# A change to a kernel

A Trainium2 kernel in raw Bass. Each change is traced through the code before it is run; then its result is given, and at the end why.

## The inputs

The reference program's inputs, by name, type and shape:

~~~text
L0_attn_x: float32 [4, 512, 256]
L0_attn_W_K: float32 [16, 128, 256]
L0_attn_W_Q: float32 [16, 128, 256]
L0_attn_W_V: float32 [16, 128, 256]
L0_attn_W_O: float32 [256, 2048]
L0_ffn_down_w: float32 [256, 128]
L0_ffn_down_b: float32 [128]
L0_ffn_up_w: float32 [128, 256]
L0_ffn_up_b: float32 [256]
L0_ffn_router_w: float32 [256, 8]
L0_ffn_router_b: float32 [8]
L0_ffn_shared_w1: float32 [128, 128]
L0_ffn_shared_b1: float32 [128]
L0_ffn_shared_w2: float32 [128, 128]
L0_ffn_shared_b2: float32 [128]
L0_ffn_core_w: float32 [256, 256]
L0_ffn_core_b: float32 [256]
L0_ffn_e0_w1: float32 [128, 128]
L0_ffn_e0_b1: float32 [128]
L0_ffn_e0_w2: float32 [128, 128]
L0_ffn_e0_b2: float32 [128]
L0_ffn_e1_w1: float32 [128, 256]
L0_ffn_e1_b1: float32 [256]
L0_ffn_e1_w2: float32 [256, 128]
L0_ffn_e1_b2: float32 [128]
L0_ffn_e2_w1: float32 [128, 384]
L0_ffn_e2_b1: float32 [384]
L0_ffn_e2_w2: float32 [384, 128]
L0_ffn_e2_b2: float32 [128]
L0_ffn_e3_w1: float32 [128, 512]
L0_ffn_e3_b1: float32 [512]
L0_ffn_e3_w2: float32 [512, 128]
L0_ffn_e3_b2: float32 [128]
L0_ffn_e4_w1: float32 [128, 128]
L0_ffn_e4_b1: float32 [128]
L0_ffn_e4_w2: float32 [128, 128]
L0_ffn_e4_b2: float32 [128]
L0_ffn_e5_w1: float32 [128, 256]
L0_ffn_e5_b1: float32 [256]
L0_ffn_e5_w2: float32 [256, 128]
L0_ffn_e5_b2: float32 [128]
L0_ffn_e6_w1: float32 [128, 384]
L0_ffn_e6_b1: float32 [384]
L0_ffn_e6_w2: float32 [384, 128]
L0_ffn_e6_b2: float32 [128]
L0_ffn_e7_w1: float32 [128, 512]
L0_ffn_e7_b1: float32 [512]
L0_ffn_e7_w2: float32 [512, 128]
L0_ffn_e7_b2: float32 [128]
L0_c: float32 [4, 256]
L0_wmod: float32 [256, 1536]
~~~

## The kernel

This version passes the check below. Parts that the changes do not touch are left out, as marked.

~~~python
from contextlib import ExitStack
import concourse.bass as bass
from concourse import mybir
F32 = mybir.dt.float32
F32R = mybir.dt.float32r
U32 = mybir.dt.uint32
ALU = mybir.AluOpType
ACT = mybir.ActivationFunctionType
AX = mybir.AxisListType
B, S, D, H, DH = 4, 512, 256, 16, 128
NU = B * H
NG = 4
# ... lines 13 to 18 stand in the diff
F_END = 3856
W2_END = NC * 128
C_ID, C_MASK, C_EXM, C_IOTA, C_COST, C_RB, C_ONE, C_END = 0, 128, 640, 800, 808, 816, 824, 832
B_DOWN, B_SH1, B_B1, B_SH2, B_END = 0, 1, 2, 22, 23
P_OFF = [0, 128, 384, 768]
S_AT = [(1, 0), (2, 256), (1, 128), (0, 0)]
S_ORDER = [(1, [0, 2]), (0, [3]), (2, [1])]
T_OFF = [0, 512, 1024, 896]
T_AT = [0, 0, 0, 384]
T_COLS = {0: (0, 512), 1: (512, 1024), 2: (1024, 1280)}
T_ORDER = [(2, [2]), (1, [1, 3]), (0, [0])]
# ... lines 30 to 55 stand in the diff
        if i + 2 < NU:
            plan += [("q", i + 2), ("k", i + 2)]
        if i + 1 < NU:
# ... lines 59 to 116 stand in the diff
    for ev in plan:
        if ev[0] in MISC:
# ... lines 119 to 129 left out
    for ev in plan:
        if ev[0] in ("h", "h2"):
            wo_before[ev] = sum(1 for w in plan[:plan.index(ev)] if w[0] == "wo")
    with ExitStack() as ctx:
        def sb(name, cols, dt=F32, parts=128):
            return ctx.enter_context(nc.sbuf_tensor(name, [parts, cols], dt))
        def sem(name):
            return ctx.enter_context(nc.semaphore(name))
        hh, hl = sb("hh", 4096, F32R), sb("hl", 4096, F32R)
        W = [sb("W0", 8192, F32R), sb("W1", 8192, F32R)]
        X = sb("X", 4096)
        tmp = sb("tmp", 1024)
        fb = sb("fb", 1024)
        stage = sb("stage", 2048)
        cc = sb("cc", C_END)
        gab = sb("gab", 2048)
        bc = sb("bc", B_END)
# ... lines 147 to 153 stand in the diff
        nb = sb("nb", 4)
# ... lines 155 to 160 stand in the diff
        g0z = sb("g0z", 320, F32R)
        with ExitStack() as att:
# ... lines 163 to 168 left out
            PB = sa("PB", 1280)
        Gr = sb("Gr", 4096, F32R)
# ... lines 171 to 185 stand in the diff
        mf, mh, me = sem("mf"), sem("mh"), sem("me")
        s_S, s_M, s_E, s_N, s_T = (sem(n) for n in ("s_S", "s_M", "s_E", "s_N", "s_T"))
        s_ph, s_pl = sem("s_ph"), sem("s_pl")
        s_v, s_a, s_mh = sem("s_v"), sem("s_a"), sem("s_mh")
        s_ve, s_r0, s_xn = sem("s_ve"), sem("s_r0"), sem("s_xn")
# ... lines 191 to 197 stand in the diff
        s_fin, s_out = sem("s_fin"), sem("s_out")
        def bank(ev):
            return M[use[ev] % 3]
        def hT(b, k):
            s = slice(b * 1024 + k * 512, b * 1024 + k * 512 + 512)
            return hh[:, s], hl[:, s]
# ... lines 204 to 212 left out
            return ur[:, o:o + 512], ur[:, o + 512:o + 1024]
        def gx_at(t, k):
# ... lines 215 to 221 stand in the diff
            o = (n % 4) * 1024
            return Gr[:, o:o + 512], Gr[:, o + 512:o + 1024]
# ... lines 224 to 248 left out
        def _(sp):
            def load(n):
                src, _, _, w = piece(n)
                sp.dma_start(stage[:, (n % 2) * 1024:(n % 2) * 1024 + w], src).then_inc(s_st[n % 2], 16)
# ... lines 253 to 271 stand in the diff
                    sp.wait_ge(me, use[ev] + 1)
                    sp.dma_start(scw[8 * t:8 * t + 8, :], wT(t)).then_inc(s_ws[t], 16)
# ... lines 274 to 283 left out
                elif ev[0] == "up" and ev[2] == 1:
                    t = ev[1]
                    sp.wait_ge(s_fin, 2 * t + 2)
                    sp.dma_start(out[:, t * 1024:t * 1024 + 1024],
                                 X[:, t * 1024:t * 1024 + 1024]).then_inc(s_out, 16)
            sp.wait_ge(s_out, 16 * B)
# ... lines 290 to 296 stand in the diff
            ln_no = 0
            pool_chain = 0
# ... lines 299 to 309 stand in the diff
                    pool.wait_ge(s_gd, 32)
                    flat = scr.rearrange("(o a) b n -> o (a b n)", o=1)
                    pool.dma_start(gab[:], flat.broadcast_to([128, 2048])).then_inc(s_g, 16)
                if ev[0] == "acc" and ev[2] > 0:
                    _, t, e = ev
                    i = 8 * t + e - 1
                    pool.wait_ge(s_ac, acc_no[(t, e)] + 1)
# ... lines 317 to 323 stand in the diff
                    pool.wait_ge(s_wh, n + 1)
                    pool.tensor_tensor(lo, stage[:, (n % 2) * 1024:(n % 2) * 1024 + w], hi.bitcast(F32),
                                       ALU.subtract).then_inc(s_wl, 1)
                if ev[0] == "wo":
                    _, p, c2 = ev
                    a = unit(2 * p)[1] * 1024 + c2 * 512
                    pool.wait_ge(me, use[ev] + 1)
                    if p:
# ... lines 332 to 346 stand in the diff
                    g = gab[:, 1024 + t * 256:1280 + t * 256].rearrange("p (a n) -> p a n", a=1)
                    y = X[:, t * 1024 + c * 512:t * 1024 + c * 512 + 512].rearrange("p (a n) -> p a n", a=2)
                    pool.wait_ge(me, use[ev] + 1)
                    pool.tensor_tensor(f, f, g.broadcast_to([128, 2, 256]), ALU.mult).then_inc(s_a, 1)
                    pool_chain += 1
                    pool.wait_ge(s_a, pool_chain)
                    pool.tensor_tensor(y, y, f, ALU.add).then_inc(s_fin, 1)
        @block.scalar
# ... lines 355 to 367 stand in the diff
                    act.wait_ge(s_st[n % 2], 16 * (n // 2 + 1))
                    if piece_after(n):
                        act.wait_ge(mf, use[piece_after(n)] + 1)
                    act.copy(wt(slot, a, w)[0], stage[:, (n % 2) * 1024:(n % 2) * 1024 + w]).then_inc(s_wh, 1)
# ... lines 372 to 380 left out
                elif kind in ("q", "k", "v", "z"):
# ... lines 382 to 384 left out
                    elif kind == "k":
                        dst = qk[:, 1024:1536]
                    elif kind == "v":
                        o = (ev[1] % 2) * 1024 + ev[2] * 512
                        dst = vh[:, o:o + 512]
# ... lines 390 to 429 stand in the diff
                                   bias=bc[:, B_DOWN:B_DOWN + 1]).then_inc(s_v, 1)
# ... lines 431 to 446 stand in the diff
                    bias = bc[:, B_SH1:B_SH1 + 1] if j == 0 else bc[:, B_B1 + j - 1:B_B1 + j]
                    act.wait_ge(s_f1, n + 1)
                    act.wait_ge(s_gl, n - 1) if n >= 2 else None
                    act.activation(G32[:, (n % 2) * 512:(n % 2) * 512 + 512], PS[n % 3][:], ACT.Gelu,
                                   bias=bias).then_inc(s_v, 1)
                    act.activation(Gs(n)[0], PS[n % 3][:], ACT.Gelu, bias=bias).then_inc(s_gh, 1)
        @block.tensor
        def _(pe):
            def mm3(o, lhs, rhs, start, stop, **kw):
                pe.matmul(o, lhs[0], rhs[0], start=start, stop=False, **kw)
                pe.matmul(o, lhs[0], rhs[1], start=False, stop=False, **kw)
                return pe.matmul(o, lhs[1], rhs[0], start=False, stop=stop, **kw)
            ln_no = 0
            for ev in plan:
# ... lines 461 to 466 left out
                if kind == "mod":
                    pe.wait_ge(s_wm, 16)
                    pe.wait_ge(s_sil, 2)
                    wm = PB[:, 0:1024].rearrange("p (k n) -> p k n", k=2)
                    sl = sil[:, 16:24].rearrange("p (k n) -> p k n", k=2)
                    for n in range(4):
                        for k in range(2):
# ... lines 474 to 490 stand in the diff
                        pe.wait_ge(s_xn, ln_no + 1)
                        ln_no += 1
                    if m == 0:
                        pe.wait_ge(s_c, 16)
# ... lines 495 to 497 left out
                    ins.then_inc(mf, 1)
                elif kind in ("q", "k"):
                    g, b, h = unit(ev[1])
# ... lines 501 to 507 stand in the diff
                    ins.then_inc(mf, 1)
# ... lines 509 to 515 stand in the diff
                                      wt(g % 2, 2048 + 512 * k + 128 * h, 256), k == 0, k == 1)
                    ins.then_inc(mf, 1)
                elif kind == "S":
# ... lines 519 to 525 stand in the diff
                        if u > 0:
                            pe.wait_ge(s_E, 3 * u - 3 + n + 1)
# ... lines 528 to 545 left out
                elif kind == "z":
# ... lines 547 to 556 left out
                    ins.then_inc(mf, 1)
                elif kind == "wo":
# ... lines 559 to 565 stand in the diff
                            ins = mm3(o[:, 256 * c:256 * c + 256], lane(zs(h), 256 * c2 + 128 * c, 128),
                                      wt(g % 2, 3072 + 256 * h, 256), n == 0, n == 1)
# ... lines 568 to 574 stand in the diff
                            l, r = hTc(b, k, c), wt(0, F_RT + 8 * k, 8)
                            ins = mm3(o[:, 8 * c:8 * c + 8], l, r, k == 0, k == 1)
# ... lines 577 to 583 stand in the diff
                    ins.then_inc(mf, 1)
# ... lines 585 to 595 left out
                elif kind == "w2":
                    n = ev[1]
                    t, j = divmod(n, NC + 1)
                    X_ = acc_no[EXP_OF(n)]
                    first, last = first_chunk[EXP_OF(n)] == n, last_chunk[EXP_OF(n)] == n
# ... lines 601 to 608 stand in the diff
                    ins = mm3(PT[X_ % 2][:], w, Gs(n), first, last)
# ... lines 610 to 628 stand in the diff
                    for c in range(4):
                        ins = pe.matmul(o[0:8, 128 * c:128 * c + 128], wg[:, 32 * t + 8 * c:32 * t + 8 * c + 8],
                                        ident, start=True, stop=True)
                    ins.then_inc(mf, 1)
                elif kind == "D":
# ... lines 634 to 640 stand in the diff
                    pe.wait_ge(s_oc, t + 1)
                    pe.wait_ge(s_xl, 2 * t + 2)
# ... lines 643 to 652 left out
        def _(v):
            chain = [0]
            s_l = ctx.enter_context(nc.semaphore("s_l"))
            def link(ins):
                chain[0] += 1
                ins.then_inc(s_l, 1)
# ... lines 659 to 665 stand in the diff
                for c in range(parts):
# ... lines 667 to 717 stand in the diff
                    _, b, k = ev
                    o = 0 if kind == "h" else 16
                    hi, lo = hT(b, k)
# ... lines 721 to 769 left out
                elif kind == "wo":
# ... lines 771 to 778 left out
                    if p == 0:
                        v.wait_ge(s_g, 16)
                    ga = gab[:, b * 256:b * 256 + 256].rearrange("p (a n) -> p a n", a=1)
# ... lines 782 to 793 stand in the diff
                    L = rt[:, 0:32]
# ... lines 795 to 813 stand in the diff
                    link(v.reciprocal(mx, mx))
                    link(v.tensor_tensor(pr3, pr3, per(mx), ALU.mult))
# ... lines 816 to 821 left out
                    link(ins)
                    idx = rt[:, 0:32]
# ... lines 824 to 830 stand in the diff
                    link(v.tensor_tensor(gb_, ga_, ee, ALU.mult))
                    a3 = rt[:, 32:64].rearrange("p (a n) -> p a n", a=4)
# ... lines 833 to 840 left out
                    v.wait_ge(s_wg, r_no + 1)
# ... lines 842 to 859 stand in the diff
                        v.wait_ge(s_gd, 32)
                    elif ev[1] >= 2:
                        v.wait_ge(s_ws[ev[1] - 2], 16)
                        v.wait_ge(mf, use[("D", ev[1] - 2)] + 1)
# ... lines 864 to 881 stand in the diff
                        if i >= 2:
                            v.wait_ge(s_pa, i - 1)
                        v.tensor_tensor(prod[:, (i % 2) * 512:(i % 2) * 512 + 512], PT[n % 2][:], wb_at(i),
# ... lines 885 to 891 stand in the diff
                    v.tensor_tensor(ol[:], acc_at(t), oh[:].bitcast(F32), ALU.subtract).then_inc(s_oc, 1)
                elif kind == "dn":
                    v.wait_ge(mh, rd[ev] + 1)
                    xv += 1
                    v.wait_ge(s_v, xv)
# ... lines 897 to 909 stand in the diff
                    v.wait_ge(s_gh, n + 1)
                    v.wait_ge(s_v, xv)
                    hi, lo = Gs(n)
# ... lines 913 to 923 left out
def kernel(**inputs):
# ... lines 925 to 927 left out
    A = {k: np.asarray(v) for k, v in inputs.items()}
# ... lines 929 to 934 left out
    wo = A["L0_attn_W_O"].reshape(256, 4, 4, 128).transpose(1, 3, 2, 0).reshape(4, 128, 1024)
# ... lines 936 to 941 left out
    bcol = np.concatenate([A[f + "down_b"][:, None], A[f + "shared_b1"][:, None], b1,
                           A[f + "shared_b2"][:, None]], 1)
# ... lines 944 to 953 left out
    wm = A["L0_wmod"]
    wm = np.concatenate([wm[:, 0:768], wm[:, 1280:1536], wm[:, 768:1280]], 1)
    ins = {
        "x": rowsplit(A["L0_attn_x"].reshape(2048, 256)),
        "ct": rowsplit(np.ascontiguousarray(A["L0_c"].T)),
        "wmod": np.concatenate([rowsplit(wm[:, 0:512]), rowsplit(wm[:, 512:])], 1),
        "wat": wat, "wfa": wfa, "wfb": wfb, "cst": cst, "bcol": bcol, "b2": b2,
        "ub": A[f + "up_b"][None], "cb": A[f + "core_b"][None],
# ... lines 962 to 974 left out
~~~

## The check

Each version is built for the chip and then run in the instruction-level simulator with its race detector on. The run must end, and the outputs must be finite and agree with the reference within bounds. A version can fail by a data race, a semaphore race, a deadlock, NaN or inf, wrong values, a read of memory that it has not written, or a refusal by the build. The simulator fills memory that was never written with NaN and refuses most reads of bytes that still belong to an earlier tile.

## Change 1, to the kernel above

~~~diff
--- before.py
+++ after.py
@@ -13,6 +13,8 @@
 HID = [128, 256, 384, 512, 128, 256, 384, 512]
 NC = sum(HID) // 128
 EXPERT = [e for e, h in enumerate(HID) for _ in range(h // 128)]
+LAG = 3
+EULER = 2.718281828459045
 INV = 1.0 / float(DH) ** 0.5
 BIG = 3.0e38
 F_W1, F_DOWN, F_CORE, F_SH1, F_SH2, F_UP, F_RT = 0, 2560, 2816, 3328, 3456, 3584, 3840
@@ -30,26 +32,27 @@
 def unit(u):
     return u // 16, (u % 16) // 4, u % 4
 def attention_plan():
-    at = {}
-    def put(i, *events):
-        at.setdefault(i, []).extend(events)
+    pre, post = {}, {}
     for b in (1, 2, 3):
-        put(3 * b - 3, ("lnp", b))
-        put(3 * b - 2, ("h", b, 0), ("h", b, 1))
+        post.setdefault(3 * b - 3, []).append(("lnp", b))
+        post.setdefault(3 * b - 2, []).append(("lnn", b))
+        post.setdefault(3 * b - 2, []).extend([("h", b, 0), ("h", b, 1)])
     for n in range(4, 16):
-        put(16 * (n // 4 - 1) + 5 + 2 * (n % 4), ("wh", n))
+        pre.setdefault(16 * (n // 4 - 1) + 5 + 2 * (n % 4), []).append(("wh", n))
     for n in range(16, 20):
-        put(34 + n, ("wh", n))
+        pre.setdefault(34 + n, []).append(("wh", n))
     for b in range(3):
-        put(53 + 4 * b, ("x2", b))
-        put(54 + 4 * b, ("h2", b, 0), ("h2", b, 1))
-        put(55 + 4 * b, ("r", b))
-    put(57, ("wt", 0))
-    put(61, ("wt", 1))
-    put(62, ("wh", 20), ("wh", 21))
-    put(63, ("wh", 22))
-    plan = [("lnp", 0), ("mod",), ("h", 0, 0), ("h", 0, 1), ("wh", 0), ("wh", 1), ("q", 0), ("k", 0), ("mod2",),
+        post.setdefault(53 + 4 * b, []).append(("x2", b))
+        post.setdefault(54 + 4 * b, []).extend([("x2n", b), ("h2", b, 0), ("h2", b, 1)])
+    for b in range(2):
+        post.setdefault(55 + 4 * b, []).append(("r", b))
+        pre.setdefault(56 + 4 * b, []).append(("ra", b))
+        post.setdefault(56 + 4 * b, []).append(("rb", b))
+        post.setdefault(57 + 4 * b, []).append(("wt", b))
+    pre.setdefault(62, []).extend([("wh", 20), ("wh", 21)])
+    plan = [("wh", 0), ("lnp", 0), ("mod",), ("lnn", 0), ("wh", 1), ("h", 0, 0), ("h", 0, 1), ("q", 0), ("k", 0),
             ("S", 0), ("wh", 2), ("q", 1), ("k", 1), ("norm", 0), ("v", 0, 0), ("v", 0, 1), ("T", 0), ("wh", 3)]
+    post[0] = [("mg",), ("ms",), ("d0",)] + post[0]
     for i in range(NU):
         if i + 1 < NU:
             plan.append(("S", i + 1))
@@ -59,58 +62,54 @@
             plan.append(("norm", i + 1))
         if i >= 2:
             plan.append(("wo", i // 2 - 1, i % 2))
+        plan += pre.get(i, [])
         plan.append(("z", i))
         if i + 2 < NU:
             plan.append(("v", i // 2 + 1, i % 2))
-        plan += at.get(i, [])
+        plan += post.get(i, [])
         if i + 1 < NU:
             plan.append(("T", i + 1))
-    plan += [("wo", NU // 2 - 1, 0), ("wo", NU // 2 - 1, 1)]
+        if i + 2 == NU:
+            plan.append(("dn", 0))
     return plan
 def ffn_plan():
-    chunks = [(t, j) for t in range(B) for j in range(NC + 1)]
-    at = {(0, 1): [("x2", 3), ("dt",), ("D", 0)], (0, 4): [("h2", 3, 0), ("h2", 3, 1)],
-          (0, 8): [("r", 3)],
-          (0, 10): [("gx", 0)], (0, 12): [("dn", 1)], (0, 14): [("wt", 2)], (0, 16): [("gx", 1)]}
+    last = NU // 2 - 1
+    at = {(0, 1): [("wh", 22), ("wo", last, 0), ("wo", last, 1), ("wl", 0), ("wl", 1)],
+          (0, 2): [("x2", 3)], (0, 3): [("x2n", 3)],
+          (0, 4): [("h2", 3, 0)], (0, 5): [("h2", 3, 1), ("wl", 2), ("wl", 3)],
+          (0, 7): [("hs", 0, 0)], (0, 9): [("gx", 0, 0), ("hs", 0, 1)], (0, 11): [("gx", 0, 1)],
+          (0, 12): [("r", 2)], (0, 13): [("dn", 1)], (0, 14): [("ra", 2)], (0, 16): [("rb", 2)],
+          (0, 17): [("dt",)], (1, 12): [("r", 3)], (1, 14): [("ra", 3)], (1, 16): [("rb", 3)],
+          (1, 11): [("wt", 2)], (2, 11): [("wt", 3)]}
     for t in range(1, B):
-        at[t, 1] = [("D", t)]
-        at[t, 3] = [("o", t - 1)]
-        at[t, 5] = [("up", t - 1, 0)]
-        at[t, 7] = [("up", t - 1, 1)]
+        at[t, 5] = [("D", t - 1), ("o", t - 1)]
+        at[t, 7] = [("up", t - 1, 0)]
+        at[t, 9] = [("up", t - 1, 1)]
+        at.setdefault((t, 13), []).append(("hs", t, 0))
+        at.setdefault((t, 15), []).extend([("gx", t, 0), ("hs", t, 1)])
+        at.setdefault((t, 17), []).append(("gx", t, 1))
         if t + 1 < B:
-            at[t, 10] = [("dn", t + 1)]
-            at[t, 13] = [("gx", t + 1)]
-    at[1, 9] = [("wt", 3)]
-    plan = [("wl", 0), ("wl", 1), ("d0",), ("dn", 0)]
-    waiting = []
-    for n in range(len(chunks) + 2):
-        if n < len(chunks):
+            at.setdefault((t, 19), []).append(("dn", t + 1))
+    chunks = B * (NC + 1)
+    plan = []
+    for n in range(chunks + LAG):
+        if n < chunks:
             plan.append(("w1", n))
-        if n >= 2:
-            plan.append(("w2", n - 2))
-        for ev in at.get(divmod(n, NC + 1), []):
-            plan.append(ev)
-            if ev == ("h2", 3, 1):
-                plan += [("wl", 2), ("wl", 3)]
-            if ev[0] == "D":
-                plan += [x for acc in waiting for x in acc]
-                waiting = []
-        if n >= 2 and EXP_OF(n - 2) != EXP_OF(n - 1):
-            t, e = EXP_OF(n - 2)
-            acc = [("acc", t, e)]
+        if n >= LAG:
+            plan.append(("w2", n - LAG))
+        plan += at.get(divmod(n, NC + 1), [])
+        if n >= LAG and EXP_OF(n - LAG) != EXP_OF(n - LAG + 1):
+            t, e = EXP_OF(n - LAG)
+            plan.append(("acc", t, e))
             if e and 8 * t + e + 3 < 8 * B:
-                acc.append(("wl", 8 * t + e + 3))
-            if ("D", t) in plan:
-                plan += acc
-            else:
-                waiting.append(acc)
-    plan += [("o", B - 1), ("up", B - 1, 0), ("up", B - 1, 1)]
+                plan.append(("wl", 8 * t + e + 3))
+    plan += [("D", B - 1), ("o", B - 1), ("up", B - 1, 0), ("up", B - 1, 1)]
     return plan
 def EXP_OF(n):
     t, j = divmod(n, NC + 1)
     return t, (0 if j == 0 else 1 + EXPERT[j - 1])
 MISC = {"h": True, "q": True, "k": True, "v": True, "z": True, "wo": False, "h2": True, "r": False,
-        "dn": True, "up": False, "wt": False, "D": False}
+        "dn": True, "up": False, "wt": False, "D": False, "mg": False, "ms": False, "dt": False}
 def build(nc, x, ct, wmod, wat, wfa, wfb, cst, bcol, b2, ub, cb, out, scr, scw):
     plan = attention_plan() + ffn_plan()
     use, rd = {}, {}
@@ -147,7 +146,7 @@
         rows = sb("rows", 128 + 1024, parts=8)
         oub = sb("oub", 256)
         modt = sb("modt", 32)
-        sil = sb("sil", 24)
+        sil = sb("sil", 32)
         mv = sb("mv", 8 + 24)
         rs = sb("rs", 16)
         sm = sb("sm", 4)
@@ -155,6 +154,7 @@
         ri = sb("ri", 4)
         wg = sb("wg", 128)
         rt = sb("rt", 256)
+        ebase = sb("ebase", 32)
         ru = sb("ru", 32, U32)
         g0 = sb("g0", 20 + 160 + 8)
         Dm = sb("Dm", 128, parts=8)
@@ -171,15 +171,16 @@
         ur = sb("ur", 2048, F32R)
         gxh, gxl = sb("gxh", 2048, F32R), sb("gxl", 2048, F32R)
         oh, ol = sb("oh", 512, F32R), sb("ol", 512, F32R)
+        prod = sb("prod", 1024)
         G32 = sb("G32", 1024)
-        prod = sb("prod", 1024)
+        u0 = sb("u0", 512)
         PS = [ctx.enter_context(nc.psum_tensor(f"S{n}", [128, 512], F32)) for n in range(3)]
         PT = [ctx.enter_context(nc.psum_tensor(f"T{n}", [128, 512], F32)) for n in range(2)] + [PS[2]]
         M = [ctx.enter_context(nc.psum_tensor(f"M{n}", [128, 512], F32)) for n in range(3)]
         ident = cc[:, C_ID:C_ID + 128]
         mask = cc[:, C_MASK:C_MASK + 512]
         s_x = [sem(f"s_x{b}") for b in range(B)]
-        s_ct, s_wm, s_wm2, s_c, s_b, s_g = (sem(n) for n in ("s_ct", "s_wm", "s_wm2", "s_c", "s_b", "s_g"))
+        s_ct, s_wm, s_wm2, s_c, s_b, s_bc, s_g = (sem(n) for n in ("s_ct", "s_wm", "s_wm2", "s_c", "s_b", "s_bc", "s_g"))
         s_st = [sem("s_st0"), sem("s_st1")]
         s_wh, s_wl, s_wd = sem("s_wh"), sem("s_wl"), sem("s_wd")
         s_sil, s_mod, s_mc, s_gr, s_gd = (sem(n) for n in ("s_sil", "s_mod", "s_mc", "s_gr", "s_gd"))
@@ -191,7 +192,7 @@
         s_lg, s_le, s_wg = sem("s_lg"), sem("s_le"), sem("s_wg")
         s_f1, s_gh, s_gl, s_o, s_ac = (sem(n) for n in ("s_f1", "s_gh", "s_gl", "s_o", "s_ac"))
         s_y, s_hs, s_xg, s_xl = (sem(n) for n in ("s_y", "s_hs", "s_xg", "s_xl"))
-        s_g0, s_gz, s_dt, s_dc, s_dd, s_dm = (sem(n) for n in ("s_g0", "s_gz", "s_dt", "s_dc", "s_dd", "s_dm"))
+        s_g0, s_gz, s_dt, s_dc = (sem(n) for n in ("s_g0", "s_gz", "s_dt", "s_dc"))
         s_pa, s_oc = sem("s_pa"), sem("s_oc")
         s_ws = [sem(f"s_ws{t}") for t in range(B)]
         s_wb = [sem(f"s_wb{n}") for n in range(4)]
@@ -215,7 +216,7 @@
             o = (t % 2) * 1024 + k * 512
             return gxh[:, o:o + 512], gxl[:, o:o + 512]
         def u32(t):
-            return stage[:, 512:1024] if t else fb[:, 512:1024]
+            return stage[:, 512:1024] if t else u0[:]
         def acc_at(t):
             return stage[:, 1024 + (t % 2) * 512:1536 + (t % 2) * 512]
         def Gs(n):
@@ -253,19 +254,20 @@
             def load_x(b):
                 sp.dma_start(X[:, b * 1024:b * 1024 + 1024], x[:, b * 1024:b * 1024 + 1024]).then_inc(s_x[b], 16)
             load_x(0)
+            load(0)
             sp.dma_start(cc[:], cst).then_inc(s_c, 16)
-            load(0)
             load(1)
+            sp.dma_start(X[:, 2048:4096], wmod[:, 1024:3072]).then_inc(s_wm2, 16)
             load_x(1)
             for ev in plan:
-                if ev[0] == "mod2":
-                    sp.wait_ge(s_mod, 2)
+                if ev[0] == "ms":
+                    sp.wait_ge(mf, use[ev] + 1)
                     load_x(2)
                     load_x(3)
                 elif ev[0] == "wh":
                     n = ev[1]
                     if n + 2 < 23:
-                        sp.wait_ge(s_wd, n + 1) if n < 2 else sp.wait_ge(s_wl, n - 1)
+                        sp.wait_ge(s_wl, n) if n else sp.wait_ge(s_wd, 1)
                         load(n + 2)
                 elif ev[0] == "wt":
                     t = ev[1]
@@ -290,7 +292,8 @@
         @block.gpsimd
         def _(pool):
             pool.memset(rs[:, 12:16], -0.5).then_inc(s_mh, 1)
-            pool.dma_start(bc[:], bcol).then_inc(s_b, 16)
+            pool.memset(ebase[:], float(EULER)).then_inc(s_mh, 1)
+            pool.dma_start(bc[:], bcol).then_inc(s_bc, 16)
             pool.dma_start(rows[:, 0:128], b2).then_inc(s_b, 16)
             pool.dma_start(oub[:], ub.broadcast_to([128, 256])).then_inc(s_b, 16)
             pool.dma_start(gab[:, 0:256], cb.broadcast_to([128, 256])).then_inc(s_b, 16)
@@ -299,11 +302,11 @@
             for ev in plan:
                 if ev[0] in ("lnp", "x2"):
                     if ln_no == 0:
-                        pool.wait_ge(s_mh, 1)
+                        pool.wait_ge(s_mh, 2)
                     pool.wait_ge(s_ve, ln_no + 1)
                     pool.tensor_tensor(rs[:, 4:8], rs[:, 0:4], rs[:, 12:16], ALU.pow).then_inc(s_r0, 1)
                     ln_no += 1
-                if ev[0] == "mod2":
+                if ev[0] == "mg":
                     pool.wait_ge(s_gr, 1)
                     for n in range(2):
                         pool.dma_start(scr[n], rows[0:4, 640 + 256 * n:896 + 256 * n]).then_inc(s_gd, 16)
@@ -317,7 +320,12 @@
                     pool.wait_ge(s_pa, i) if i else None
                     pool.tensor_tensor(acc_at(t), acc_at(t), prod[:, (i % 2) * 512:(i % 2) * 512 + 512],
                                        ALU.add).then_inc(s_pa, 1)
-                if ev[0] == "wh" and ev[1] >= 2:
+                if ev[0] in ("ra", "rb"):
+                    pool.wait_ge(s_lg, 2 * ev[1] + (1 if ev[0] == "ra" else 2))
+                    dst, src = (rt[:, 64:96], rt[:, 32:64]) if ev[0] == "ra" else (rt[:, 168:172], rt[:, 160:164])
+                    w = 32 if ev[0] == "ra" else 4
+                    pool.tensor_tensor(dst, ebase[:, 0:w], src, ALU.pow).then_inc(s_le, 1)
+                if ev[0] == "wh" and ev[1] >= 1:
                     n = ev[1]
                     _, slot, a, w = piece(n)
                     hi, lo = wt(slot, a, w)
@@ -332,15 +340,13 @@
                         pool.wait_ge(s_y, 2 * p + c2 - 1)
                     pool.tensor_tensor(X[:, a:a + 512], X[:, a:a + 512], fb[:, c2 * 512:c2 * 512 + 512],
                                        ALU.add).then_inc(s_y, 1)
-                if ev[0] == "gx":
-                    t = ev[1]
+                if ev[0] == "hs":
+                    _, t, k = ev
                     pool.wait_ge(me, use[("h2", t, 1)] + 1)
-                    pool.wait_ge(s_wl, 21)
-                    for k in range(2):
-                        a, l = hT(t, k)
-                        pool.wait_ge(s_xg, 2 * t + k)
-                        pool.tensor_tensor(stage[:, 0:512], a.bitcast(F32), l.bitcast(F32),
-                                           ALU.add).then_inc(s_hs, 1)
+                    pool.wait_ge(s_wl, 22)
+                    a, l = hT(t, k)
+                    pool.wait_ge(s_xg, 2 * t + k)
+                    pool.tensor_tensor(stage[:, 0:512], a.bitcast(F32), l.bitcast(F32), ALU.add).then_inc(s_hs, 1)
                 if ev[0] == "up":
                     _, t, c = ev
                     f = fb[:, c * 512:c * 512 + 512].rearrange("p (a n) -> p a n", a=2)
@@ -355,13 +361,26 @@
         def _(act):
             act.dma_start(sil[:, 0:8], ct).then_inc(s_ct, 16)
             act.dma_start(PB[:, 0:1024], wmod[:, 0:1024]).then_inc(s_wm, 16)
-            act.dma_start(X[:, 2048:4096], wmod[:, 1024:3072]).then_inc(s_wm2, 16)
-            r_no = 0
+            def exps(u, ns):
+                for n in ns:
+                    bk, chunks = S_ORDER[n]
+                    act.wait_ge(s_M, 3 * u + n + 1)
+                    if u > 0 and n == 0:
+                        act.wait_ge(s_N, u)
+                    for i in chunks:
+                        w = 128 * (i + 1)
+                        a = S_AT[i][1]
+                        ins = act.activation(PB[:, P_OFF[i]:P_OFF[i] + w], PS[bk][:, a:a + w], ACT.Exp,
+                                             bias=nb[:, i:i + 1], scale=-1.0, accum_out=sm[:, i:i + 1])
+                    ins.then_inc(s_E, 1)
             for ev in plan:
                 kind = ev[0]
                 if kind == "mod":
                     act.wait_ge(s_ct, 16)
                     act.activation(sil[:, 8:16], sil[:, 0:8], ACT.Exp, scale=-1.0).then_inc(s_sil, 1)
+                    act.wait_ge(s_bc, 16)
+                    act.activation(g0[:, 0:20], bc[:, B_B1:B_B1 + 20], ACT.Gelu).then_inc(s_g0, 1)
+                    act.activation(sil[:, 24:32], sil[:, 0:8], ACT.Exp)
                 elif kind == "wh":
                     n = ev[1]
                     _, slot, a, w = piece(n)
@@ -390,40 +409,22 @@
                     else:
                         dst = zs(ev[1] % 4)[0]
                     act.copy(dst, bank(ev)[:]).then_inc(mh, 1)
+                    if kind == "q" and ev[1] >= 2:
+                        exps(ev[1] - 1, [1, 2])
                 elif kind == "S":
                     u = ev[1]
-                    for n, (bk, chunks) in enumerate(S_ORDER):
-                        act.wait_ge(s_M, 3 * u + n + 1)
-                        if u > 0 and n == 0:
-                            act.wait_ge(s_N, u)
-                        for i in chunks:
-                            w = 128 * (i + 1)
-                            a = S_AT[i][1]
-                            ins = act.activation(PB[:, P_OFF[i]:P_OFF[i] + w], PS[bk][:, a:a + w], ACT.Exp,
-                                                 bias=nb[:, i:i + 1], scale=-1.0, accum_out=sm[:, i:i + 1])
-                        ins.then_inc(s_E, 1)
+                    exps(u, [0] if 1 <= u < NU - 1 else [0, 1, 2])
                 elif kind == "T":
                     u = ev[1]
                     for n, (bk, _) in enumerate(T_ORDER):
                         a, z = T_COLS[bk]
                         act.wait_ge(s_T, 3 * u + n + 1)
                         act.copy(pth[:, a:z], PT[bk][:, 0:z - a]).then_inc(s_ph, 1)
-                elif kind == "r":
-                    act.wait_ge(s_lg, 2 * r_no + 1)
-                    act.activation(rt[:, 64:96], rt[:, 32:64], ACT.Exp).then_inc(s_le, 1)
-                    act.wait_ge(s_lg, 2 * r_no + 2)
-                    act.activation(rt[:, 168:172], rt[:, 160:164], ACT.Exp).then_inc(s_le, 1)
-                    r_no += 1
-                elif kind == "d0":
-                    act.wait_ge(s_b, 64)
-                    act.activation(g0[:, 0:20], bc[:, B_B1:B_B1 + 20], ACT.Gelu).then_inc(s_g0, 1)
                 elif kind == "dn":
                     t = ev[1]
                     act.wait_ge(mf, use[ev] + 1)
                     if t == 0:
-                        act.wait_ge(s_b, 64)
-                    if t == 0:
-                        act.wait_ge(s_y, NU)
+                        act.wait_ge(s_T, 3 * NU)
                     else:
                         act.wait_ge(s_xl, 2 * t)
                     act.activation(u32(t), bank(ev)[:], ACT.Gelu,
@@ -431,16 +432,16 @@
                     act.activation(u_at(t)[0], bank(ev)[:], ACT.Gelu,
                                    bias=bc[:, B_DOWN:B_DOWN + 1]).then_inc(mh, 1)
                 elif kind == "gx":
-                    t = ev[1]
-                    act.wait_ge(me, use[("dn", t)] + 1)
+                    _, t, k = ev
+                    if k:
+                        act.wait_ge(s_xl, 2 * t + 1)
+                    elif t:
+                        act.wait_ge(me, use[("dn", t)] + 1)
                     if t >= 2:
                         act.wait_ge(mf, use[("up", t - 2, 1)] + 1)
-                    for k in range(2):
-                        act.wait_ge(s_hs, 2 * t + k + 1)
-                        if k:
-                            act.wait_ge(s_xl, 2 * t + 1)
-                        act.activation(stage[:, 512:1024], stage[:, 0:512], ACT.Gelu).then_inc(s_v, 1)
-                        act.activation(gx_at(t, k)[0], stage[:, 0:512], ACT.Gelu).then_inc(s_xg, 1)
+                    act.wait_ge(s_hs, 2 * t + k + 1)
+                    act.activation(stage[:, 512:1024], stage[:, 0:512], ACT.Gelu).then_inc(s_v, 1)
+                    act.activation(gx_at(t, k)[0], stage[:, 0:512], ACT.Gelu).then_inc(s_xg, 1)
                 elif kind == "w1":
                     n = ev[1]
                     t, j = divmod(n, NC + 1)
@@ -474,17 +475,18 @@
                             ins = pe.matmul(PS[0][:, 4 * n:4 * n + 4], wm[:, k, 128 * n:128 * n + 128], sl[:, k, :],
                                             start=(k == 0), stop=(k == 1))
                     ins.then_inc(s_mod, 1)
-                elif kind == "mod2":
+                elif kind == "mg":
                     pe.wait_ge(s_wm2, 16)
-                    pe.wait_ge(s_mc, 1)
                     wm = X[:, 2048:4096].rearrange("p (k n) -> p k n", k=2)
                     for k in range(2):
-                        pe.matmul(PS[1][0:4, :], sl[:, k, :], wm[:, k, 0:512], start=(k == 0), stop=(k == 1))
+                        ins = pe.matmul(o[0:4, :], sl[:, k, :], wm[:, k, 0:512], start=(k == 0), stop=(k == 1))
+                    ins.then_inc(mf, 1)
+                elif kind == "ms":
                     for n in range(4):
                         for k in range(2):
-                            ins = pe.matmul(PS[0][:, 4 * n:4 * n + 4], wm[:, k, 512 + 128 * n:640 + 128 * n],
+                            ins = pe.matmul(o[:, 4 * n:4 * n + 4], wm[:, k, 512 + 128 * n:640 + 128 * n],
                                             sl[:, k, :], start=(k == 0), stop=(k == 1))
-                    ins.then_inc(s_mod, 1)
+                    ins.then_inc(mf, 1)
                 elif kind in ("h", "h2"):
                     _, b, k = ev
                     if k == 0:
@@ -501,7 +503,7 @@
                     if h == 0:
                         pe.wait_ge(me, use[("h", b, 1)] + 1)
                         pc = 4 * g + (kind == "k")
-                        pe.wait_ge(s_wd, pc + 1) if g == 0 else pe.wait_ge(s_wl, pc - 1)
+                        pe.wait_ge(s_wl, pc) if pc else pe.wait_ge(s_wd, 1)
                     a = (kind == "k") * 1024 + h * 128
                     for k in range(2):
                         ins = mm3(o[:], wt(g % 2, a + 512 * k, 128), hT(b, k), k == 0, k == 1)
@@ -509,7 +511,7 @@
                 elif kind == "v":
                     _, p, c2 = ev
                     g, b, h = unit(2 * p)
-                    pe.wait_ge(s_wl, 4 * g + 1)
+                    pe.wait_ge(s_wl, 4 * g + 2)
                     for c in range(2):
                         for k in range(2):
                             ins = mm3(o[:, 256 * c:256 * c + 256], hTc(b, k, 2 * c2 + c),
@@ -519,7 +521,7 @@
                     u = ev[1]
                     pe.wait_ge(me, use[("k", u)] + 1)
                     if u == 0:
-                        pe.wait_ge(s_gr, 1)
+                        pe.wait_ge(s_mc, 1)
                     q = (qk[:, 0:512], qk[:, 512:1024])
                     kk = (qk[:, 1024:1536], qk[:, 1536:2048])
                     for n, (bk, chunks) in enumerate(S_ORDER):
@@ -559,7 +561,7 @@
                     _, p, c2 = ev
                     g = unit(2 * p)[0]
                     pe.wait_ge(me, use[("z", 2 * p + 1)] + 1)
-                    pe.wait_ge(s_wl, 4 * g + 2)
+                    pe.wait_ge(s_wl, 4 * g + 3)
                     for c in range(2):
                         for n in range(2):
                             h = (2 * p + n) % 4
@@ -568,7 +570,7 @@
                     ins.then_inc(mf, 1)
                 elif kind == "r":
                     b = ev[1]
-                    pe.wait_ge(s_wl, 18)
+                    pe.wait_ge(s_wl, 19)
                     pe.wait_ge(me, use[("h2", b, 1)] + 1)
                     for c in range(4):
                         for k in range(2):
@@ -577,7 +579,7 @@
                     ins.then_inc(mf, 1)
                 elif kind == "dn":
                     t = ev[1]
-                    pe.wait_ge(s_wl, 18)
+                    pe.wait_ge(s_wl, 19)
                     pe.wait_ge(me, use[("h2", t, 1)] + 1)
                     for k in range(2):
                         ins = mm3(o[:], wt(0, F_DOWN + 128 * k, 128), hT(t, k), k == 0, k == 1)
@@ -601,8 +603,8 @@
                     pe.wait_ge(s_gl, n + 1)
                     if n == 0:
                         pe.wait_ge(s_pl, 3 * NU)
-                    if n == 1:
-                        pe.wait_ge(s_wl, 21)
+                    if t == 0 and j and (j - 1) % 8 == 0:
+                        pe.wait_ge(s_wl, 20 + (j - 1) // 8)
                     if first and X_ >= 2:
                         pe.wait_ge(s_ac, X_ - 1)
                     w = wt(0, F_SH2, 128) if j == 0 else wt(1, 128 * (j - 1), 128)
@@ -610,19 +612,18 @@
                     if last:
                         ins.then_inc(s_o, 1)
                 elif kind == "dt":
-                    pe.wait_ge(s_wl, 21)
+                    pe.wait_ge(s_wl, 22)
                     pe.wait_ge(s_gz, 1)
-                    o = M[use[("D", 0)] % 3]
-                    pe.wait_ge(me, use[("D", 0)] - 2)
                     for c in range(NC):
                         w = wt(1, 128 * c, 128)
-                        ins = mm3(o[:, 0:8], w, (g0z[:, 8 * c:8 * c + 8], g0z[:, 160 + 8 * c:168 + 8 * c]),
-                                  c == 0, c == NC - 1)
+                        g = g0z[:, 16 * c:16 * c + 16]
+                        pe.matmul(o[:, 0:16], w[0], g, start=(c == 0), stop=False)
+                        ins = pe.matmul(o[:, 0:16], w[1], g, start=False, stop=(c == NC - 1))
                     ins.then_inc(s_dt, 1)
                     pe.wait_ge(s_dc, 1)
                     pe.matmul(o[0:8, 128:256], g0[:, 180:188], ident, start=True, stop=False)
                     pe.matmul(o[0:8, 128:256], cc[0:8, C_ONE:C_ONE + 8], rows[0:8, 0:128],
-                              start=False, stop=True).then_inc(s_dd, 1)
+                              start=False, stop=True).then_inc(mf, 1)
                 elif kind == "wt":
                     t = ev[1]
                     pe.wait_ge(s_wg, t + 1)
@@ -634,7 +635,7 @@
                     t = ev[1]
                     pe.wait_ge(me, use[("wt", t)] + 1)
                     if t == 0:
-                        pe.wait_ge(s_dm, 1)
+                        pe.wait_ge(me, use[("dt",)] + 1)
                     pe.matmul(o[:], Dm[0:8, :], wT(t), start=True, stop=True).then_inc(mf, 1)
                 elif kind == "up":
                     _, t, c2 = ev
@@ -659,7 +660,9 @@
                 v.wait_ge(s_l, chain[0])
             def bcast(ap, shape):
                 return ap.broadcast_to(shape)
-            def normal(n, src, parts=4):
+            def per(ap):
+                return bcast(ap.rearrange("p (a n) -> p a n", n=1), [128, 4, 8])
+            def stats(src, parts=4):
                 for c in range(parts):
                     ins = v.bn_stats(mv[:, 8 + 6 * c:14 + 6 * c], src[:, 256 * c:256 * c + 256])
                 link(ins)
@@ -667,51 +670,69 @@
                     ins = v.bn_aggr(mv[:, 2 * c:2 * c + 2], mv[:, 8 + 6 * c:14 + 6 * c])
                 link(ins)
                 v.tensor_scalar(rs[:, 0:4], mv[:, 1:8:2], 1e-5, None, ALU.add).then_inc(s_ve, 1)
+            def normal(n, src, parts=4):
                 v.wait_ge(s_r0, n + 1)
                 for c in range(parts):
                     ins = v.tensor_scalar(tmp[:, 256 * c:256 * c + 256], src[:, 256 * c:256 * c + 256],
                                           mv[:, 2 * c:2 * c + 1], rs[:, 4 + c:5 + c], ALU.subtract, ALU.mult)
                 ins.then_inc(s_xn, 1)
+            def silu():
+                v.wait_ge(s_ct, 16)
+                v.wait_ge(s_sil, 1)
+                link(v.tensor_scalar(sil[:, 16:24], sil[:, 8:16], 1.0, None, ALU.add))
+                link(v.reciprocal(sil[:, 16:24], sil[:, 16:24]))
+                v.tensor_tensor(sil[:, 16:24], sil[:, 16:24], sil[:, 0:8], ALU.mult).then_inc(s_sil, 1)
             ln_no = 0
             r_no = 0
+            tmp_read = [use[("h", b, 1)] + 1 for b in range(B)] + [use[("h2", b, 1)] + 1 for b in range(B)]
             fb_held = [0, 0]
             xv = 0
             for ev in plan:
                 kind = ev[0]
                 if kind == "mod":
-                    v.wait_ge(s_sil, 1)
-                    link(v.tensor_scalar(sil[:, 16:24], sil[:, 8:16], 1.0, None, ALU.add))
-                    link(v.reciprocal(sil[:, 16:24], sil[:, 16:24]))
-                    v.tensor_tensor(sil[:, 16:24], sil[:, 16:24], sil[:, 0:8], ALU.mult).then_inc(s_sil, 1)
                     v.wait_ge(s_mod, 1)
                     v.tensor_copy(modt[:, 0:8], PS[0][:, 0:8])
                     v.tensor_scalar(modt[:, 8:16], PS[0][:, 8:16], 1.0, None, ALU.add).then_inc(s_mc, 1)
-                elif kind == "mod2":
-                    v.wait_ge(s_b, 64)
+                elif kind == "mg":
+                    v.wait_ge(s_b, 48)
+                    v.wait_ge(s_bc, 16)
                     v.tensor_tensor(oub[:], oub[:], gab[:, 0:256], ALU.add)
-                    v.tensor_scalar(bc[:, B_SH2:B_SH2 + 1], bc[:, B_SH2:B_SH2 + 1], 0.1, None, ALU.mult)
-                    v.wait_ge(s_mod, 2)
-                    v.tensor_copy(modt[:, 16:24], PS[0][:, 0:8])
-                    v.tensor_scalar(modt[:, 24:32], PS[0][:, 8:16], 1.0, None, ALU.add)
-                    rg = rows[0:4, 640:1152]
-                    link(v.tensor_scalar(rg, PS[1][0:4, :], -1.0, 0.25, ALU.mult, ALU.max))
-                    link(v.tensor_tensor(rg, PS[1][0:4, :], rg, ALU.max))
-                    sg = PB[0:4, 0:512]
-                    link(v.tensor_scalar(sg, PS[1][0:4, :], 0.0, 2.0, ALU.is_ge, ALU.mult))
+                    link(v.tensor_scalar(bc[:, B_SH2:B_SH2 + 1], bc[:, B_SH2:B_SH2 + 1], 0.1, None, ALU.mult))
+                    v.wait_ge(mf, use[ev] + 1)
+                    rg, o = rows[0:4, 640:1152], bank(ev)[0:4, :]
+                    link(v.tensor_scalar(rg, o, -1.0, 0.25, ALU.mult, ALU.max))
+                    link(v.tensor_tensor(rg, o, rg, ALU.max))
+                    sg = gab[0:4, 0:512]
+                    v.tensor_scalar(sg, o, 0.0, 2.0, ALU.is_ge, ALU.mult).then_inc(me, 1)
+                    v.wait_ge(me, use[ev] + 1)
                     v.scalar_tensor_tensor(out=rg, in0=sg, scalar=-1.0, in1=rg, op0=ALU.add,
                                            op1=ALU.mult).then_inc(s_gr, 1)
-                elif kind == "wh" and ev[1] < 2:
+                elif kind == "ms":
+                    v.wait_ge(mf, use[ev] + 1)
+                    v.tensor_copy(modt[:, 16:24], bank(ev)[:, 0:8])
+                    v.tensor_scalar(modt[:, 24:32], bank(ev)[:, 8:16], 1.0, None, ALU.add).then_inc(me, 1)
+                elif kind == "wh" and ev[1] == 0:
                     n = ev[1]
                     _, slot, a, w = piece(n)
                     hi, lo = wt(slot, a, w)
                     v.wait_ge(s_wh, n + 1)
                     v.tensor_tensor(lo, stage[:, n * 1024:n * 1024 + w], hi.bitcast(F32), ALU.subtract)\
                      .then_inc(s_wd, 1)
-                elif kind == "lnp":
+                elif kind in ("lnp", "x2"):
                     b = ev[1]
-                    v.wait_ge(s_x[b], 16)
-                    if b:
-                        v.wait_ge(mf, use[("h", b - 1, 1)] + 1)
+                    if kind == "lnp":
+                        v.wait_ge(s_x[b], 16)
+                    else:
+                        v.wait_ge(s_y, 2 * (25 + 2 * b) + 2)
+                    if ln_no:
+                        v.wait_ge(s_xn, ln_no)
+                    stats(X[:, b * 1024:b * 1024 + 1024])
+                    if kind == "lnp" and b == 0:
+                        silu()
+                elif kind in ("lnn", "x2n"):
+                    b = ev[1]
+                    if ln_no:
+                        v.wait_ge(mf, tmp_read[ln_no - 1])
                     normal(ln_no, X[:, b * 1024:b * 1024 + 1024])
                     ln_no += 1
                 elif kind in ("h", "h2"):
@@ -782,12 +803,6 @@
                     v.tensor_tensor(fb[:, c2 * 512:c2 * 512 + 512].rearrange("p (a n) -> p a n", a=2),
                                     bank(ev)[:].rearrange("p (a n) -> p a n", a=2), bcast(ga, [128, 2, 256]),
                                     ALU.mult).then_inc(me, 1)
-                elif kind == "x2":
-                    b = ev[1]
-                    v.wait_ge(s_y, 2 * (25 + 2 * b) + 2)
-                    v.wait_ge(mf, use[("h2", b - 1, 1) if b else ("h", 3, 1)] + 1)
-                    normal(ln_no, X[:, b * 1024:b * 1024 + 1024])
-                    ln_no += 1
                 elif kind == "r":
                     b = ev[1]
                     v.wait_ge(mf, use[ev] + 1)
@@ -795,19 +810,18 @@
                     L3 = L.rearrange("p (a n) -> p a n", a=4)
                     rb = cc[:, C_RB:C_RB + 8].rearrange("p (a n) -> p a n", a=1)
                     co = cc[:, C_COST:C_COST + 8].rearrange("p (a n) -> p a n", a=1)
-                    io = cc[:, C_IOTA:C_IOTA + 8].rearrange("p (a n) -> p a n", a=1)
                     v.tensor_tensor(L3, bank(ev)[:, 0:32].rearrange("p (a n) -> p a n", a=4),
                                     bcast(rb, [128, 4, 8]), ALU.add).then_inc(me, 1)
                     v.wait_ge(me, use[ev] + 1)
                     link(v.tensor_tensor(L3, L3, bcast(co, [128, 4, 8]), ALU.subtract))
                     mx = rt[:, 96:100]
-                    def per(ap):
-                        return bcast(ap.rearrange("p (a n) -> p a n", n=1), [128, 4, 8])
                     link(v.tensor_reduce(mx, L3, AX.X, ALU.max))
                     e0 = rt[:, 32:64]
                     v.tensor_tensor(e0.rearrange("p (a n) -> p a n", a=4), L3, per(mx), ALU.subtract)\
                      .then_inc(s_lg, 1)
+                elif kind == "ra":
                     v.wait_ge(s_le, 2 * r_no + 1)
+                    mx = rt[:, 96:100]
                     pr = rt[:, 64:96]
                     pr3 = pr.rearrange("p (a n) -> p a n", a=4)
                     link(v.tensor_reduce(mx, pr3, AX.X, ALU.add))
@@ -824,7 +838,11 @@
                     link(v.tensor_copy(idx, ru[:]))
                     v.tensor_tensor(rt[:, 160:164], rt[:, 129:160:8], rt[:, 128:160:8], ALU.subtract)\
                      .then_inc(s_lg, 1)
+                elif kind == "rb":
+                    b = ev[1]
                     v.wait_ge(s_le, 2 * r_no + 2)
+                    idx = rt[:, 0:32]
+                    io = cc[:, C_IOTA:C_IOTA + 8].rearrange("p (a n) -> p a n", a=1)
                     ee, ga_, gb_ = rt[:, 168:172], rt[:, 172:176], rt[:, 176:180]
                     link(v.tensor_scalar(ga_, ee, 1.0, None, ALU.add))
                     link(v.reciprocal(ga_, ga_))
@@ -842,18 +860,22 @@
                     r_no += 1
                 elif kind == "d0":
                     v.wait_ge(s_g0, 1)
+                    v.wait_ge(s_c, 16)
                     gz = g0[:, 20:180]
                     a = g0[:, 0:20].rearrange("p (a n) -> p a n", n=1)
                     ex = cc[:, C_EXM:C_EXM + 160].rearrange("p (a n) -> p a n", n=8)
                     link(v.tensor_tensor(gz.rearrange("p (a n) -> p a n", n=8), ex, bcast(a, [128, 20, 8]), ALU.mult))
-                    link(v.tensor_copy(g0z[:, 0:160], gz))
-                    v.tensor_tensor(g0z[:, 160:320], gz, g0z[:, 0:160].bitcast(F32), ALU.subtract).then_inc(s_gz, 1)
+                    gz3 = gz.rearrange("p (a n) -> p a n", n=8)
+                    z3 = g0z[:].rearrange("p (a n) -> p a n", n=16)
+                    link(v.tensor_copy(z3[:, :, 0:8], gz3))
+                    v.tensor_tensor(z3[:, :, 8:16], gz3, z3[:, :, 0:8].bitcast(F32), ALU.subtract).then_inc(s_gz, 1)
                 elif kind == "dt":
-                    o = M[use[("D", 0)] % 3]
+                    o = bank(ev)
                     v.wait_ge(s_dt, 1)
-                    v.tensor_copy(g0[:, 180:188], o[:, 0:8]).then_inc(s_dc, 1)
-                    v.wait_ge(s_dd, 1)
-                    v.tensor_copy(Dm[0:8, :], o[0:8, 128:256]).then_inc(s_dm, 1)
+                    link(v.tensor_copy(g0[:, 180:188], o[:, 0:8]))
+                    v.tensor_tensor(g0[:, 180:188], g0[:, 180:188], o[:, 8:16], ALU.add).then_inc(s_dc, 1)
+                    v.wait_ge(mf, use[ev] + 1)
+                    v.tensor_copy(Dm[0:8, :], o[0:8, 128:256]).then_inc(me, 1)
                 elif kind == "wt":
                     v.wait_ge(mf, use[ev] + 1)
                     if ev[1] == 0:
@@ -864,18 +886,20 @@
                     v.tensor_copy(wT(ev[1]), bank(ev)[0:8, :]).then_inc(me, 1)
                 elif kind == "D":
                     t = ev[1]
+                    v.wait_ge(s_pa, 8 * t + 8)
                     v.wait_ge(mf, use[ev] + 1)
-                    if t == 0:
-                        v.wait_ge(s_wl, 21)
-                    v.tensor_scalar(acc_at(t), bank(ev)[:], bc[:, B_SH2:B_SH2 + 1], None, ALU.add).then_inc(me, 1)
+                    v.tensor_tensor(acc_at(t), acc_at(t), bank(ev)[:], ALU.add).then_inc(me, 1)
                 elif kind == "acc":
                     _, t, e = ev
                     n = acc_no[(t, e)]
                     v.wait_ge(s_o, n + 1)
                     if e == 0:
-                        v.wait_ge(me, use[("D", t)] + 1)
-                        v.scalar_tensor_tensor(out=acc_at(t), in0=PT[n % 2][:], scalar=0.1, in1=acc_at(t),
-                                               op0=ALU.mult, op1=ALU.add).then_inc(s_ac, 1)
+                        if t == 0:
+                            v.wait_ge(s_wl, 21)
+                        if t >= 2:
+                            v.wait_ge(s_oc, t - 1)
+                        v.tensor_scalar(acc_at(t), PT[n % 2][:], 0.1, bc[:, B_SH2:B_SH2 + 1], ALU.mult,
+                                        ALU.add).then_inc(s_ac, 1)
                     else:
                         i = 8 * t + e - 1
                         v.wait_ge(s_wb[i % 4], 16 * (i // 4 + 1))
@@ -885,7 +909,7 @@
                                         ALU.mult).then_inc(s_ac, 1)
                 elif kind == "o":
                     t = ev[1]
-                    v.wait_ge(s_pa, 8 * t + 8)
+                    v.wait_ge(me, use[("D", t)] + 1)
                     if t:
                         v.wait_ge(mf, use[("up", t - 1, 1)] + 1)
                     link(v.tensor_copy(oh[:], acc_at(t)))
@@ -897,13 +921,12 @@
                     hi, lo = u_at(ev[1])
                     v.tensor_tensor(lo, u32(ev[1]), hi.bitcast(F32), ALU.subtract).then_inc(me, 1)
                 elif kind == "gx":
-                    t = ev[1]
-                    for k in range(2):
-                        xv += 1
-                        v.wait_ge(s_xg, 2 * t + k + 1)
-                        v.wait_ge(s_v, xv)
-                        hi, lo = gx_at(t, k)
-                        v.tensor_tensor(lo, stage[:, 512:1024], hi.bitcast(F32), ALU.subtract).then_inc(s_xl, 1)
+                    _, t, k = ev
+                    xv += 1
+                    v.wait_ge(s_xg, 2 * t + k + 1)
+                    v.wait_ge(s_v, xv)
+                    hi, lo = gx_at(t, k)
+                    v.tensor_tensor(lo, stage[:, 512:1024], hi.bitcast(F32), ALU.subtract).then_inc(s_xl, 1)
                 elif kind == "w1":
                     n = ev[1]
                     xv += 1
~~~

### Trace

1. The hunks in order.
- LAG and EULER are added.
- attention_plan gains `pre`/`post`, splits lnp/lnn and r/ra/rb, turns mod2 into mg/ms, and moves d0 and `("dn", 0)` into attention.
- ffn_plan: w2 lags by 3, D moves late, hs/gx are split, and wo(31) goes to (0,1). MISC gains mg, ms, dt.
- Tensors: sil 24→32, new ebase 32, prod and G32 swapped, new u0 512.
- Semaphores: s_bc is new; s_dd and s_dm are gone.
- SP: wmod load, `s_wl` counts. Pool: ebase, the pow for ra/rb, wh from 1, hs.
- ACT: `exps`, g0 Gelu in mod, gx per k.
- PE: mg, ms, s_wl constants, dt with 16 columns.
- DVE: stats/normal/silu, mg/ms, ra/rb, d0/dt, D adding into acc.

2. Weight counts. DVE now splits only piece 0 (`s_wd`), and Pool splits n ≥ 1, so s_wl = n means pieces 1..n are done.
- `load(n + 2)` waits s_wl ≥ n, so its stage slot is free; n = 0 uses s_wd 1.
- q/k at g=0: pc=0 waits s_wd, pc=1 waits s_wl 1. At g=1 they wait 4 and 5. v waits 4g+2 and wo 4g+3, each one above the old value. r and dn wait 19 against 18, dt 22 against 21.
- w2 waits at j = 1, 9, 17 for 20, 21, 22. Pieces 20..22 hold 1024, 1024 and 512 columns, which is 8, 8 and 4 chunks. All agree.

3. Startup. DVE does wh(0), then stats, then `silu()`, which waits s_sil 1. ACT does wh(0) first and then the Exp that increments it; wh(0) needs only load(0). No cycle. PE waits s_sil 2. s_b has three DMAs and mg waits 48; bcol has s_bc, awaited by ACT before Gelu and by DVE before B_SH2.

4. mg/ms. Is X[:,2048:4096] overwritten early? SP issues load_x(2) after `mf` of ms; PE matmuls complete in program order (the Trainium skill's TensorE page), so mg is also done. `sg = gab[0:4, 0:512]` is written after the s_b wait. The broadcast into gab follows s_gd 32, which follows s_gr, which follows the read of sg. `v.wait_ge(me, use[ev] + 1)` closes the read after write on sg. S(0) now waits s_mc, which covers the only remaining early reader of PS[0]; PS[1] is no longer used before S.

5. LayerNorm halves. stats waits `s_xn >= ln_no`, so mv and rs are not overwritten before the previous normal. normal waits s_r0 and `mf, tmp_read[ln_no - 1]`. For x2(0), ln_no=4 and tmp_read[3] is h(3,1), correct. x2(3) needs s_y 64 and wo(31) stands at (0,1), ahead of (0,2).

6. exps. At S(u), 1 ≤ u ≤ 62, group 0 runs; q(u+1) runs groups 1 and 2. q(2) gives u=1 and q(63) gives u=62; u=0 and u=63 run whole. s_E still rises three per u in order. Could ACT's q copy first cause a cycle? PE issues q(u+1) after S(u); DVE's S(u) precedes its q event. The copy waits for PE's q, so S(u) has finished reading qk. No cycle in the printed lines; the S lines on DVE are left out.

7. Router. ra(b) on Pool waits s_lg 2b+1 (from r), rb waits 2b+2 (from DVE's ra); s_le is 2b+1 and 2b+2. `pow(ebase, x)` has the operand order of the existing rs pow, all SBUF, and `pool.wait_ge(s_mh, 2)` covers ebase. e to the x replaces Exp. rt[:,0:32] survives from ra to rb because r(3) at (1,12) follows rb(2) at (0,16). wt(2) at (1,11) and wt(3) at (2,11) follow their rb and D(0), D(1).

8. d0/dt. z3 holds hi 8, lo 8 per chunk. w[0]·g and w[1]·g fill 16 columns, then copy plus add sums them; the add has one PSUM input. The second start=True comes after s_dc, so clearing the bits loses nothing. s_gz comes from d0, far earlier. Dm is guarded by `me` of dt.

9. Lag 3. Gs has four slots. w1(4) writes slot 0; w2(0) is issued in step 3, and ACT waits s_f1 5 from PE's w1(4). Closed. G32 reuse has s_gl n-1. Last trip: n=86 issues w2(83), then acc(3,8), then D(3) and o(3).

10. Accumulators. acc(0,0) waits s_wl 21, freeing stage 1024:2048; piece 22 uses columns 0:512. D(t) waits s_pa 8t+8; acc(t,8) falls at (t+1,2), before (t+1,5). acc(2,0) waits s_oc 1, and o(0) is at (1,5). wl(4) is now emitted at n=4 before wl(2) at n=5. Is that harmful? Slots and s_wb are per i%4, so 0 and 2 do not mix, and acc(0,3) comes at n=9. The wl issue lines are left out.

11. hs/gx/dn over stage. hs(t,k) waits s_xg 2t+k. gx(t,1) waits s_xl 2t+1. gx(t,0), t ≥ 1, waits `me` of dn(t). dn(t+1) at (t,19) waits s_xl 2t+2 from gx(t,1) at (t,17). dn(1) at (0,13) follows gx(0,1) at (0,11). Closed.

12. Early dn(0) over reused attention memory. Sizes inferred from use: qk 2048, v 4096, z 4096, pth/ptl 2560, PB 1280, total 14080, PB last at 12800..14080. Later tensors: Gr 0, ur 4096, gxh 6144, gxl 8192, oh 10240, ol 10752, prod 11264, G32 12288, u0 13312..13824. u0 lies inside PB, whose last reader is T(63); `act.wait_ge(s_T, 3 * NU)` closes it.
u_at(0) is 4096..5120. If v's low half starts at 4096, that is slot 0, pair 30, last read by z(61), while pair 31 uses slot 1. The declarations that fix this are left out.

13. wo(31) now follows w1(0) and w1(1), which write Gs(0), Gs(1) and G32. It reads z slots 2 and 3. Gs(0) and Gs(1) sit at 0..2048, where qk fits if declared first. G32 from 12288 meets z only if z is declared immediately before PB. That order is not printed. gx over z would be ordered through Pool's wo adds and s_hs.

14. Space. The fixed part is about 38287 columns; with 14080 that makes 52367 × 4 = 209468 bytes, against about 212,800. The post-attention set of 13824 is smaller. It fits, with about 3,300 bytes left.

15. Weighing. Every printed count and wait closes, and no cycle was found. The riskiest new access is dn(0)'s write of u0 and ur during attention. The s_T wait closes u0. Any fault would most likely be a data race through the unprinted layout (steps 12, 13), then a deadlock. The forecast is a pass.

Verdict before the run: it passes the check (chance of passing: 75 in 100).

### Result

The version passed the check.

## Why change 1 passed

A near version failed with a data race:

~~~text
RaceCondition: Single-core race (core 0)
WRITE(u0) without proper synchronization with prior op WRITE(ptl) which is DVE instruction #1526, but this WRITE is only synchronized with DVE instructions through #1521.
Prior Instruction I-11896 : DVE TensorTensor wait:S[s_ph]>=190 out=[dt.float32r@ptl_set+1024:[[1280, 128], [1, 256]]] in=[dt.float32@S2_set:[[512, 128], [1, 256]], dt.float32@pth_set+1024:[[1280, 128], [1, 256]]] op=AluOpType.subtract  update:S[s_pl]++1
[cut]
~~~

From that version to this one:

~~~diff
--- before.py
+++ after.py
@@ -173,6 +173,6 @@
         oh, ol = sb("oh", 512, F32R), sb("ol", 512, F32R)
         prod = sb("prod", 1024)
+        G32 = sb("G32", 1024)
         u0 = sb("u0", 512)
-        G32 = sb("G32", 1024)
         PS = [ctx.enter_context(nc.psum_tensor(f"S{n}", [128, 512], F32)) for n in range(3)]
         PT = [ctx.enter_context(nc.psum_tensor(f"T{n}", [128, 512], F32)) for n in range(2)] + [PS[2]]
~~~

The riskiest edit moves `("dn", 0)` to just after `("T", 63)`, while the attention buffers are still in use. ACT's write of `u0` waits only for `mf` of dn and `act.wait_ge(s_T, 3 * NU)`. PE's transposes have then read `PB`, but DVE may still be writing `ptl`.

In declaration order, with attention sizes inferred from use, `prod` ends at column 12288, `G32` takes 12288 to 13312 and `u0` 13312 to 13824. `PB` is likely 12800 to 14080, so `u0` lies over `PB` alone and the s_T wait suffices.

The near version declares `u0` before `G32`, which puts `u0` at 12288 to 12800, over the end of `ptl`. Its message names exactly WRITE(u0) against DVE's write of `ptl` at +1024, with `S[s_ph]>=190`. Since 190 = 3·63 + 1, that is T(63)'s first group. No wait of dn(0) covers it.

`G32` now covers that tail, but its first write waits `s_f1` from `("w1", 0)`, which PE issues after z(63). z(63) likely waits for `ptl`; its lines are left out.

The rule, from the message and the code: a compute engine's write over reused SBUF bytes needs a wait or an explicit drain covering every earlier access to them, and s_T covers PE's reads, not DVE's later writes.

On a chip. No chip run of this version is shown, and a pass in the simulator leaves that open.

The trace in hindsight. The forecast was right. Step 12 decided it: `u0` "lies inside PB", closed by `act.wait_ge(s_T, 3 * NU)`. Its columns recount correctly, as do the 209468 bytes of step 14. 

Step 13 considered `G32` against z only. The message's `ptl` and the columns fit `ptl` directly before `PB`, so the neighbour under `G32` is likely `ptl`, which the trace did not weigh. Steps 12 and 13 rested on left-out declarations and step 6 on left-out S lines; step 10 left the wl issue lines open. The pass settles these doubts for the simulator only.

To carry over. When an event moves ahead of the end of a phase whose memory it reuses, add up the new tensor's columns and check that its waits cover every engine that last touched those bytes, since swapping two declarations can change which wait is needed.
